# A change to a kernel

A Trainium2 kernel in raw Bass. Each change is traced through the code before it is run; then its result is given, and at the end why.

## The inputs

From the reference program:

~~~python
kernel_name = 'mk_cond_seq_d2_seqx_r2_d04e05'
~~~

The reference program's inputs, by name, type and shape:

~~~text
x: float32 [2, 2048, 512]
itok_B_34_63: int32 [2]
fside_Bx16xSxS_0: float32 [2, 16, 2048, 2048]
condB_theta: float32 [2]
condB_phi: float32 [2]
mask_Bx1xSxS_bk0: bool [2, 1, 2048, 2048]
L0_cond_W_ada: float32 [512, 1024]
L0_cond_b_ada: float32 [1024]
L0_cond_Wq: float32 [512, 512]
L0_cond_bq: float32 [512]
L0_cond_Wk: float32 [512, 512]
L0_cond_bk: float32 [512]
L0_cond_Wv: float32 [512, 512]
L0_cond_bv: float32 [512]
L0_cond_Wo: float32 [512, 512]
L0_cond_bo: float32 [512]
L0_cond_W1: float32 [512, 2048]
L0_cond_b1: float32 [2048]
L0_cond_W2: float32 [2048, 512]
L0_cond_b2: float32 [512]
L0_cond_g2: float32 [512]
L0_cond_beta2: float32 [512]
~~~

## The kernel

This version passes the check below. Parts that the changes do not touch are left out, as marked.

~~~python
import math
from contextlib import ExitStack
import numpy as np
import concourse.bass as bass
from concourse import mybir
F32 = mybir.dt.float32
F32R = mybir.dt.float32r
BF16 = mybir.dt.bfloat16
U8 = mybir.dt.uint8
I32 = mybir.dt.int32
ALU = mybir.AluOpType
ACT = mybir.ActivationFunctionType
AXIS_X = mybir.AxisListType.X
P = 128
B, S, D, F = 2, 2048, 512, 2048
H = 16
DH = D // H
DB = D // P
FB = F // P
TOK = 512
QT = TOK // P
NS = S // TOK
NU = B * NS
# ... lines 24 to 29 stand in the diff
TWO_PI_2 = float(np.float32(math.floor((2 * math.pi - TWO_PI_1) * 2**21) / 2**21))
TWO_PI_3 = 2 * math.pi - TWO_PI_1 - TWO_PI_2
ROUNDER = 1.5 * 2.0**23
SIN_MAX = 3.1415925
def chain(eng, sem, base):
    count = [0]
    def link(ins):
        count[0] += 1
        ins.then_inc(sem, 1)
        eng.wait_ge(sem, base + count[0])
# ... lines 40 to 46 stand in the diff
        freq = sb("freq", [P, 2])
        t_int = sb("t_int", [P, B], I32)
        t_f32 = sb("t_f32", [P, B])
# ... lines 50 to 57 left out
        scale1 = sb("scale1", [P, B, D])
        shift = sb("shift", [P, B, D])
# ... lines 60 to 69 left out
        std = sb("std", [P, QT])
        rstd = sb("rstd", [P, QT])
# ... lines 72 to 79 left out
        bankT = [ctx.enter_context(nc.psum_tensor(f"a_T{i}", [P, TOK], F32)) for i in range(4)]
        bankG = [ctx.enter_context(nc.psum_tensor(f"a_G{i}", [P, TOK], F32)) for i in range(4)]
        const_ready = sem("const_ready")
# ... lines 83 to 108 left out
        NG = 3 * DB
        STORES = 2 * 32 + 16
        block = ctx.enter_context(nc.Block())
# ... lines 112 to 125 stand in the diff
            sp.dma_start(t_int[:], timestep.rearrange("(o b) -> o b", o=1).to_broadcast([P, B])).then_inc(small_in, 16)
            for b in range(B):
                for c in (8 + b, 12 + b):
                    sp.dma_start(angle[:, c:c + 1], theta[b:b + 1].rearrange("(o b) -> o b", o=1).to_broadcast([P, 1]), allow_slow_non_contiguous=True).then_inc(small_in, 16)
                for c in (10 + b, 14 + b):
                    sp.dma_start(angle[:, c:c + 1], phi[b:b + 1].rearrange("(o b) -> o b", o=1).to_broadcast([P, 1]), allow_slow_non_contiguous=True).then_inc(small_in, 16)
            sp.dma_start(b_ada_all[:], b_ada.rearrange("(o n) -> o n", o=1).to_broadcast([P, 2 * D])).then_inc(small_in, 16)
            sp.dma_start(bq_col[:], bq.rearrange("(c p) -> p c", p=P), allow_slow_non_contiguous=True).then_inc(small_in, 16)
            sp.dma_start(bk_col[:], bk.rearrange("(c p) -> p c", p=P), allow_slow_non_contiguous=True).then_inc(small_in, 16)
            sp.dma_start(bv_all[:], bv.rearrange("(o n) -> o n", o=1).to_broadcast([P, D])).then_inc(small_in, 16)
# ... lines 136 to 139 left out
            sp.sem_inc(xm_stored, 16)
            sp.sem_inc(pen_stored, 16)
            for i in range(4):
                sp.sem_inc(stored[i], 16)
            with sp.Fori(0, B) as b:
                with sp.Fori(0, NS) as s:
                    u = b * NS + s
                    sp.wait_ge(xm_ready, u + 1)
                    sp.dma_start(xm_scratch[bass.ds(u, 1)].rearrange("u p n -> (u p) n"),
                                 xm[:].rearrange("p t n -> p (t n)")).then_inc(xm_stored, 16)
                    for g in range(NG):
# ... lines 151 to 159 left out
                        if g < 2 * DB:
                            to = k_parts if g < DB else q_parts
# ... lines 162 to 164 left out
                        else:
                            sp.dma_start(v_heads[bass.ds(b * H, H), :, bass.ds((s * QT + i) * DH, DH)].rearrange("h p d -> p h d"),
                                         v_out[:, i, :].rearrange("p (h d) -> p h d", h=H)).then_inc(stored[i], 16)
            for i in range(4):
                sp.wait_ge(stored[i], 16 + NU * STORES)
            sp.wait_ge(xm_stored, 16 + NU * 16)
            sp.wait_ge(pen_stored, 16 + NU * 16)
        @block.scalar
        def _(act):
            act.wait_ge(angles_ready, 1)
            nc.scalar.activation(trig[:], angle[:], ACT.Sin).then_inc(sines_ready, 1)
            act.wait_ge(sines_ready, 1)
            nc.scalar.activation(emb_sig[:], trig[:, 0:8], ACT.Sigmoid).then_inc(sines_ready, 1)
            act.sem_inc(xt_ready, 4)
            with act.Fori(0, NU) as u:
                act.wait_ge(x_used, u + 1)
                act.dma_start(xin[:].rearrange("p t n -> p t n"),
                              x[bass.ds(u, 1)].rearrange("u (t p) n -> p (u t) n", p=P)).then_inc(x_in, 16)
                act.dma_start(mask_in[:], mask[bass.ds(u, 1)].rearrange("u (t p) n -> p (u t) n", p=P)).then_inc(mask_ld, 16)
                act.wait_ge(var_ready, u + 1)
                nc.scalar.activation(std[:], mean_var[:, :, 1], ACT.Sqrt, bias=eps_a[:]).then_inc(std_ready, 1)
                act.wait_ge(mask_ld, u * 16 + 16)
                act.wait_ge(pen_stored, u * 16 + 16)
                for t in range(QT):
                    nc.scalar.activation(pen[:, t, :], mask_in[:, t, :], ACT.Copy, scale=MASKED).then_inc(pen_ready, 1)
                act.wait_ge(pen_ready, u * QT + QT)
                for c in range(DB):
                    act.wait_ge(xt_psum, u * DB + c + 1 + 4)
                    act.wait_ge(proj_ready, u * NG + 12)
                    nc.scalar.copy(xT[:, c, :], bankT[c][:]).then_inc(xt_ready, 1)
        @block.vector
        def _(dve):
            link = chain(dve, a_chain, 0)
# ... lines 198 to 220 left out
            nc.vector.tensor_copy(emb_wide[:], emb_act[:].rearrange("p (c o) -> p c o", o=1).to_broadcast([P, 8, P])).then_inc(emb_ready, 1)
            for b in range(B):
                dve.wait_ge(ada_ready, 2 * b + 1)
                nc.vector.scalar_tensor_tensor(out=scale1[:, b, :], in0=bankG[2 * b][:], scalar=1.0,
                                               in1=b_ada_all[:, 0:D], op0=ALU.add, op1=ALU.add).then_inc(ada_used, 1)
                dve.wait_ge(ada_ready, 2 * b + 2)
                nc.vector.tensor_tensor(shift[:, b, :], bankG[2 * b + 1][:], b_ada_all[:, D:2 * D], ALU.add).then_inc(ada_used, 1)
            dve.sem_inc(x_used, 1)
            dve.sem_inc(proj_used, 4)
            dve.wait_ge(ada_used, 4)
            LN_LINKS, PART_LINKS = 3, 2 * DB
            with dve.Fori(0, B) as b:
                with dve.Fori(0, NS) as s:
                    u = b * NS + s
                    link = chain(dve, ln_chain, u * LN_LINKS)
# ... lines 236 to 254 left out
                    for t in range(QT):
                        last = nc.vector.tensor_tensor(xm[:, t, :], xm[:, t, :], shift[:, bass.ds(b, 1), :].rearrange("p o n -> p (o n)"), ALU.add)
                    last.then_inc(xm_ready, 1)
                    assert link.count[0] == LN_LINKS
                    link = chain(dve, part_chain, u * PART_LINKS)
                    for g in range(NG):
# ... lines 261 to 263 left out
                        if g < 2 * DB:
                            bias, scale = (bk_col, 1.0) if g < DB else (bq_col, QSCALE)
                            nc.vector.tensor_scalar(exact[:, g % 2, :], bankG[i][:], bias[:, i:i + 1], scale, ALU.add, ALU.mult).then_inc(proj_used, 1)
                            dve.wait_ge(proj_used, u * NG + g + 5)
                            link(nc.vector.tensor_copy(part_hi[:, i, :], exact[:, g % 2, :]))
                            nc.vector.tensor_tensor(part_lo[:, i, :], exact[:, g % 2, :], part_hi[:, i, :].bitcast(F32), ALU.subtract).then_inc(staged, 1)
                        else:
                            nc.vector.tensor_tensor(v_out[:, i, :], bankG[i][:], bv_all[:], ALU.add).then_inc(proj_used, 1)
        @block.tensor
        def _(pe):
            pe.wait_ge(emb_ready, 1)
            pe.wait_ge(w_ada_in, 16)
            for b in range(B):
                for half in range(2):
                    for c in range(DB):
                        last = nc.tensor.matmul(bankG[2 * b + half][:], emb_wide[:, 2 * c + b, :],
                                                w_ada[:, c, half * D:(half + 1) * D], start=(c == 0), stop=(c == DB - 1))
# ... lines 281 to 287 stand in the diff
                pe.wait_ge(xm_ready, u + 1)
                pe.wait_ge(xt_ready, u * DB + 4)
                for c in range(DB):
                    for t in range(QT):
                        last = nc.tensor.transpose(bankT[c][:, t * P:(t + 1) * P], xm[:, t, c * P:(c + 1) * P], ident[:])
                    last.then_inc(xt_psum, 1)
                pe.wait_ge(xt_ready, u * DB + 8)
                for g in range(NG):
                    i = g % 4
                    pe.wait_ge(proj_used, u * NG + g + 1)
                    for c in range(DB):
                        if g < 2 * DB:
                            w = wk if g < DB else wq
                            last = nc.tensor.matmul(bankG[i][:], w[:, c, i * P:(i + 1) * P], xT[:, c, :], start=(c == 0), stop=(c == DB - 1))
# ... lines 302 to 318 stand in the diff
        ring = sb("ring", [P, R, S])
        keys = sb("keys", [P, 2, S], F32R)
        queries = sb("queries", [P, 2, TOK], F32R)
# ... lines 322 to 337 stand in the diff
        q_in = [sem(f"q_in{i}") for i in range(2)]
        v_in = [sem(f"v_in{i}") for i in range(2)]
# ... lines 340 to 358 stand in the diff
                it = (b * (GROUPS // B) + pair) * H + h
                for j in range(R):
                    i, hh, qt = it * R + j, j // QT, j % QT
                    sp.wait_ge(turned, i * 4 + 4)
                    sp.dma_start(ring[:, j, :], side[bass.ds(b * H + h, 1), bass.ds((pair * R + j) * P, P), :].rearrange("o q k -> (o q) k")).then_inc(bias_in[j], 16)
                    if first:
                        sp.dma_start(penb[:, j, :], pen_scratch[bass.ds(b * NS + pair * 2 + hh, 1), :, qt * S:(qt + 1) * S].rearrange("o p n -> (o p) n")).then_inc(pen_in[j], 16)
                    if j == 0:
                        sp.wait_ge(scored, it * R * CH + R * CH)
                        for n, part in enumerate((0, 1, 1, 0)):
                            sp.dma_start(keys[DH * n:DH * (n + 1), bass.ds(it % 2, 1), :].rearrange("p o n -> p (o n)").bitcast(F32),
                                         k_parts[bass.ds(b * 2 + part, 1), bass.ds(h * DH, DH), :].rearrange("o d n -> (o d) n")).then_inc(k_in, 16)
                    if qt == 2:
                        sp.wait_ge(scored, it * R * CH + (R + QT * (1 + hh)) * CH)
                        for n, part in enumerate((0, 1, 0, 1)):
                            sp.dma_start(queries[DH * n:DH * (n + 1), hh, :].bitcast(F32),
                                         q_parts[bass.ds(b * 2 + part, 1), bass.ds(h * DH, DH), bass.ds((pair * 2 + hh) * TOK, TOK)].rearrange("o d n -> (o d) n")).then_inc(q_in[hh], 16)
            with sp.Fori(0, B) as b:
                with sp.Fori(0, GROUPS // B) as pair:
# ... lines 378 to 385 stand in the diff
                with pool.Fori(0, H) as h:
                    for j in range(R):
                        pool.wait_ge(bias_in[j], (g * H + h) * 16 + 16)
                        pool.wait_ge(pen_in[j], g * 16 + 16)
                        nc.gpsimd.tensor_tensor(ring[:, j, :], ring[:, j, :], penb[:, j, :], ALU.add).then_inc(masked, 1)
        def known(v):
            return isinstance(v, int)
        def live(number, count):
            return not known(number) or 0 <= number < count
        def need(eng, s, v):
            if not known(v) or v > 0:
                eng.wait_ge(s, v)
        def trips(eng, step):
            for j in range(R):
                step(0, j)
            with eng.Fori(1, TRIPS) as it:
                for j in range(R):
                    step(it, j)
            for j in range(R):
# ... lines 405 to 422 stand in the diff
                    dve.wait_ge(scored, SCORED0 + i * CH + c + 1)
                    if c == 0:
# ... lines 425 to 459 stand in the diff
            def load_values(it, hh):
# ... lines 461 to 507 stand in the diff
                    if j == 0 and c == 0:
                        pe.wait_ge(k_in, it * 64 + 64)
# ... lines 510 to 568 stand in the diff
        wo = sb("wo", [P, DB, D])
        w1 = sb("w1", [P, DB, F])
        w2 = sb("w2", [P, FB, D])
        b1_col = sb("b1_col", [P, FB])
        b1_scaled = sb("b1_scaled", [P, FB])
        bo_all, b2_all, g2_all, beta2_all = (sb(n, [P, D]) for n in ("bo_all", "b2_all", "g2_all", "beta2_all"))
# ... lines 575 to 581 stand in the diff
        stats = sb("stats_c", [P, QT, 6])
        mean_var = sb("mean_var_c", [P, QT, 2])
        std = sb("std_c", [P, QT])
        rstd = sb("rstd_c", [P, QT])
        hn = sb("hn", [P, QT, D])
        hT = sb("hT", [P, 2, DB, TOK])
        gate = sb("gate", [P, 2, TOK])
        hidden = sb("hidden", [P, 4, TOK])
# ... lines 590 to 593 left out
        acc = [ctx.enter_context(nc.psum_tensor(f"c_acc{i}", [P, D], F32)) for i in range(QT)]
        up = [ctx.enter_context(nc.psum_tensor(f"c_up{i}", [P, TOK], F32)) for i in range(2)]
        fore = [ctx.enter_context(nc.psum_tensor(f"c_fore{i}", [P, TOK], F32)) for i in range(2)]
# ... lines 597 to 604 stand in the diff
        c_chain = sem("c_chain")
        c_var, c_std = sem("c_var"), sem("c_std")
# ... lines 607 to 617 left out
        block = ctx.enter_context(nc.Block())
        def need(eng, s, v):
            if not isinstance(v, int) or v > 0:
# ... lines 621 to 626 stand in the diff
            with eng.Fori(0, NU - 1) as u:
                for f in range(FB + 2):
# ... lines 629 to 631 left out
            for f in range(FB + 2):
                ffn(NU - 1, f)
        @block.sync
        def _(sp):
# ... lines 636 to 653 stand in the diff
        def _(pool):
            pool.wait_ge(xm_ld, 16)
            for c in range(4):
                pool.dma_start(w1[:, :, c * D:(c + 1) * D], W1.rearrange("(c p) n -> p c n", p=P)[:, :, c * D:(c + 1) * D]).then_inc(w1_in, 16)
            for c in range(4):
                pool.dma_start(w2[:, 4 * c:4 * c + 4, :], W2.rearrange("(c p) n -> p c n", p=P)[:, 4 * c:4 * c + 4, :]).then_inc(w2_in, 16)
            pool.sem_inc(y_ready, 2)
            def finish(u):
                for t in range(QT):
                    pool.wait_ge(rotated, u * QT + t + 1)
                    need(pool, y_stored[t % 2], u * 32 + (t // 2) * 16)
                    nc.gpsimd.tensor_tensor(y_out[:, t % 2, :], rot_a[:, t % 2, :], rot_b[:, t % 2, :], ALU.add).then_inc(y_ready, 1)
                    pool.wait_ge(y_ready, u * QT + t + 3)
                    pool.dma_start(out[bass.ds(u, 1), t * P:(t + 1) * P, :].rearrange("o p n -> (o p) n"),
                                   y_out[:, t % 2, :]).then_inc(y_stored[t % 2], 16)
            finish(0)
            with pool.Fori(1, NU) as u:
                finish(u)
            for i in range(2):
                pool.wait_ge(y_stored[i], NU * QT // 2 * 16)
# ... lines 674 to 684 stand in the diff
                if f >= FB - DB:
                    c = f - (FB - DB)
                    act.wait_ge(h_turned, v * DB + c + 1)
                    nc.scalar.copy(hT[:, bass.ds(v % 2, 1), c, :].rearrange("p o n -> p (o n)"), fore[c % 2][:]).then_inc(hT_ready, 1)
            def ffn(u, f):
                if f < FB:
                    act.wait_ge(up_done, u * FB + f + 1)
                    act.wait_ge(hid_ready, u * FB + f + 3)
                    nc.scalar.activation(gate[:, f % 2, :], up[f % 2][:], ACT.Sigmoid, scale=1.702,
                                         bias=b1_scaled[:, f:f + 1]).then_inc(gate_ready, 1)
            act.wait_ge(consts_ready, 1)
# ... lines 696 to 712 stand in the diff
                    nc.vector.tensor_tensor(x2_v[:, t, :], fore[t % 2][:], xm_in[:, t, :], ALU.add).then_inc(x2_ready, 1)
                if f == 8:
                    dve.wait_ge(x2_ready, v * QT + QT)
# ... lines 716 to 737 stand in the diff
                if f == 11:
                    for t in range(QT):
                        last = nc.vector.tensor_tensor(x2_v[:, t, :], x2_v[:, t, :], b2_all[:], ALU.add)
                    link(last, LINKS)
            def ffn(u, f):
                if f < FB:
                    dve.wait_ge(gate_ready, u * FB + f + 1)
                    dve.wait_ge(down_done, u * FB + f + 1)
                    nc.vector.scalar_tensor_tensor(out=hidden[:, f % 4, :], in0=up[f % 2][:], scalar=b1_col[:, f:f + 1],
                                                   in1=gate[:, f % 2, :], op0=ALU.add, op1=ALU.mult).then_inc(hid_ready, 1)
                if f == FB + 1:
                    dve.wait_ge(down_done, u * FB + FB + 4)
                    for t in range(QT):
                        nc.vector.tensor_tensor(y[:, t, :], acc[t][:], of(x2, u)[:, t, :], ALU.add).then_inc(acc_read, 1)
                    for t in range(QT):
# ... lines 753 to 757 left out
                        for k in range(2):
                            cos_k = cosines[:, bass.ds(u // NS, 1), k:k + 1].rearrange("p o n -> p (o n)")
                            sin_k = sines[:, bass.ds(u // NS, 1), k:k + 1].rearrange("p o n -> p (o n)")
                            nc.vector.tensor_scalar(to_a[:, :, k, :], pairs[:, :, k, :], cos_k, None, ALU.mult)
                            nc.vector.tensor_scalar(to_b[:, :, k, 0], pairs[:, :, k, 1], sin_k, None, ALU.mult)
                            last = nc.vector.tensor_scalar(to_b[:, :, k, 1], pairs[:, :, k, 0], sin_k, -1.0, ALU.mult, ALU.mult)
                        last.then_inc(rotated, 1)
            nc.vector.memset(eps_c[:], EPS)
            for b in range(B):
                for k in range(2):
                    nc.vector.tensor_copy(sines[:, b, k:k + 1], trig[:, 8 + 2 * k + b:9 + 2 * k + b])
                    nc.vector.tensor_copy(cosines[:, b, k:k + 1], trig[:, 12 + 2 * k + b:13 + 2 * k + b])
            dve.wait_ge(vec_in, 80)
            nc.vector.tensor_scalar(b1_scaled[:], b1_col[:], 1.702, None, ALU.mult).then_inc(consts_ready, 1)
            dve.wait_ge(consts_ready, 1)
            dve.sem_inc(hid_ready, 4)
            dve.sem_inc(acc_read, 4)
            supertiles(dve, ffn, front)
        @block.tensor
# ... lines 777 to 791 stand in the diff
                        pe.wait_ge(ctxT_ready, v * DB + DB)
                    else:
                        pe.wait_ge(x2_ready, v * QT + t - 1)
                    for c in range(DB):
                        last = nc.tensor.matmul(fore[t % 2][:], ctxT[:, c, t * P:(t + 1) * P], wo[:, c, :], start=(c == 0), stop=(c == DB - 1))
                    last.then_inc(wo_done, 1)
                elif f >= FB - DB:
# ... lines 799 to 803 left out
                    for t in range(QT):
                        last = nc.tensor.transpose(fore[c % 2][:, t * P:(t + 1) * P], hn[:, t, c * P:(c + 1) * P], ident[:])
                    last.then_inc(h_turned, 1)
            def ffn(u, f):
# ... lines 808 to 810 left out
                if f < FB:
                    pe.wait_ge(hid_ready, u * FB + f + 3)
                    for c in range(DB):
                        last = nc.tensor.matmul(up[f % 2][:], w1[:, c, f * P:(f + 1) * P], hT[:, bass.ds(u % 2, 1), c, :].rearrange("p o n -> p (o n)"),
# ... lines 815 to 825 left out
            pe.sem_inc(down_done, 4)
            pe.wait_ge(wo_in, 16)
            supertiles(pe, ffn, front)
def build(nc, a, out):
    q_parts = nc.dram_tensor("q_parts", (B * 2, D, S), F32, kind="Internal").ap()
    k_parts = nc.dram_tensor("k_parts", (B * 2, D, S), F32, kind="Internal").ap()
# ... lines 832 to 851 stand in the diff
    import numpy as _np
    import concourse.bacc as _bacc
# ... lines 854 to 857 left out
    arrays["x"] = _np.ascontiguousarray(inputs["x"]).reshape(NU, TOK, D)
    arrays["fside_Bx16xSxS_0"] = _np.ascontiguousarray(inputs["fside_Bx16xSxS_0"]).reshape(B * H, S, S)
    arrays["mask_Bx1xSxS_bk0"] = _np.ascontiguousarray(inputs["mask_Bx1xSxS_bk0"]).reshape(NU, TOK, S)
    half = D // 2
    arrays["freqs"] = _np.exp(_np.arange(half, dtype=_np.float32) * _np.float32(-math.log(10000.0) / (half - 1)))
    aps = {n: nc.dram_tensor(f"in_{n}", v.shape, _mybir.dt.from_np(v.dtype), kind="ExternalInput").ap() for n, v in arrays.items()}
    out = nc.dram_tensor("out_0", (NU, TOK, D), _mybir.dt.float32, kind="ExternalOutput").ap()
    build(nc, aps, out)
    r = _run(nc, [{f"in_{n}": v for n, v in arrays.items()}], core_ids=[0])
    return r.results[0]["out_0"].reshape(B, S, D)
~~~

## The check

Each version is built for the chip and then run in the instruction-level simulator with its race detector on. The run must end, and the outputs must be finite and agree with the reference within bounds. A version can fail by a data race, a semaphore race, a deadlock, NaN or inf, wrong values, a read of memory that it has not written, or a refusal by the build. The simulator fills memory that was never written with NaN and refuses most reads of bytes that still belong to an earlier tile.

## Change 1, to the kernel above

~~~diff
--- before.py
+++ after.py
@@ -24,6 +24,8 @@
 KB = S // P
 EPS = 1e-5
 MASKED = -3.0e38
+R = 2 * QT
+TRIPS = B * S // (R * P) * H
 QSCALE = 1.0 / math.sqrt(DH)
 NUM_STEPS, RESCALE = 100.0, 4000.0
 TWO_PI_1 = 6.28125
@@ -40,7 +42,7 @@
     link.count = count
     return link
 def phase_a(nc, sem, x, timestep, mask, theta, phi, W_ada, b_ada, Wq, bq, Wk, bk, Wv, bv, freqs,
-            q_parts, k_parts, v_heads, xm_scratch, pen_scratch, ident, sel4, trig):
+            q_parts, k_parts, v_heads, xm_scratch, pen_scratch, ident, trig):
     with ExitStack() as ctx:
         def sb(name, shape, dt=F32):
             return ctx.enter_context(nc.sbuf_tensor(name, shape, dt))
@@ -112,14 +114,9 @@
         @block.gpsimd
         def _(pool):
             nc.gpsimd.memset(ident[:], 0.0).then_inc(const_ready, 1)
-            nc.gpsimd.memset(sel4[:], 0.0).then_inc(const_ready, 1)
-            pool.wait_ge(const_ready, 2)
+            pool.wait_ge(const_ready, 1)
             nc.gpsimd.affine_select(out=ident[:], in_=ident[:], compare_op=ALU.not_equal, fill=1.0,
                                     base=0, pattern=[[-1, P]], channel_multiplier=1).then_inc(const_ready, 1)
-            for j in range(4):
-                pool.wait_ge(const_ready, 3 + j)
-                nc.gpsimd.affine_select(out=sel4[:], in_=sel4[:], compare_op=ALU.not_equal, fill=1.0,
-                                        base=-DH * j, pattern=[[-1, DH]], channel_multiplier=1).then_inc(const_ready, 1)
         @block.sync
         def _(sp):
             sp.dma_start(freq[:], freqs.rearrange("(c p) -> p c", p=P), allow_slow_non_contiguous=True).then_inc(small_in, 16)
@@ -281,7 +278,7 @@
                     last.then_inc(ada_ready, 1)
             pe.sem_inc(xt_psum, 4)
             pe.sem_inc(proj_ready, 12)
-            pe.wait_ge(const_ready, 7)
+            pe.wait_ge(const_ready, 2)
             pe.wait_ge(ada_used, 4)
             pe.wait_ge(w_in, 48)
             with pe.Fori(0, NU) as u:
@@ -302,17 +299,15 @@
                         else:
                             last = nc.tensor.matmul(bankG[i][:], xT[:, c, i * P:(i + 1) * P], wv[:, c, :], start=(c == 0), stop=(c == DB - 1))
                     last.then_inc(proj_ready, 1)
-def phase_b(nc, sem, side, q_parts, k_parts, v_heads, pen_scratch, ctx_scratch, ident, sel4):
-    R = 8
+def phase_b(nc, sem, side, q_parts, k_parts, v_heads, pen_scratch, ctx_scratch, ident, sums_all, low_all):
     CH = 2
     CW = S // CH
     N = 512
     QR = KB // 4
     GROUPS = B * S // (R * P)
-    TRIPS = GROUPS * H
     NT = TRIPS * R
     UNITS = TRIPS * 2
-    assert R == 2 * QT and QR * P == N
+    assert QR * P == N
     with ExitStack() as ctx:
         def sb(name, shape, dt=F32):
             return ctx.enter_context(nc.sbuf_tensor(name, shape, dt))
@@ -322,16 +317,12 @@
         values = sb("values", [P, 2, KB, DH])
         penb = sb("penb", [P, R, S], BF16)
         probT = sb("probT", [P, 2, KB, TOK])
-        max_part = sb("max_part", [P, R, CH])
-        neg_max = sb("neg_max", [P, R])
-        sums = sb("sums", [P, R])
-        recip = sb("recip", [P, 2, QT])
+        low_part = sb("low_part", [P, R])
+        low = sb("low", [P, R])
         ctxp = sb("ctxp", [P, TOK])
-        ctx_out = sb("ctx_out", [P, 2, QT, DH])
         scores = [ctx.enter_context(nc.psum_tensor(f"scores{i}", [P, CW], F32)) for i in range(CH)]
-        bankT = [ctx.enter_context(nc.psum_tensor(f"b_T{i}", [P, N], F32)) for i in range(2)]
+        bankT = [ctx.enter_context(nc.psum_tensor(f"b_T{i}", [P, N], F32)) for i in range(3)]
         bank_ctx = ctx.enter_context(nc.psum_tensor("bank_ctx", [P, TOK], F32))
-        bank_sum = ctx.enter_context(nc.psum_tensor("bank_sum", [P, TOK], F32))
         bias_in = [sem(f"bias_in{i}") for i in range(R)]
         pen_in = [sem(f"pen_in{i}") for i in range(R)]
         k_in = sem("k_in")
@@ -340,19 +331,18 @@
         masked = sem("masked")
         scored = sem("scored")
         added = sem("added")
-        max_ready = sem("max_ready")
+        low_kept = sem("low_kept")
         exp_done = sem("exp_done")
         turned = sem("turned")
         out_act = sem("out_act")
         out_dve = sem("out_dve")
         pv_done = sem("pv_done")
         ctx_copied = sem("ctx_copied")
-        ctx_summed = sem("ctx_summed")
-        recip_ready = sem("recip_ready")
-        ctx_normed = sem("ctx_normed")
-        ctx_stored = [sem(f"ctx_stored{i}") for i in range(2)]
+        ctx_stored = sem("ctx_stored")
         SCORED0, TURNED0, PV0 = 2 * R * CH, 4 * R, 2
         block = ctx.enter_context(nc.Block())
+        def turn_bank(t, n):
+            return bankT[(0, 1, 2, 0)[n] if t % 2 == 0 else (2, 1, 0, 2)[n]]
         @block.sync
         def _(sp):
             def load_head(b, pair, h, first):
@@ -378,8 +368,7 @@
                     load_head(b, pair, 0, True)
                     with sp.Fori(1, H) as h:
                         load_head(b, pair, h, False)
-            for i in range(2):
-                sp.wait_ge(ctx_stored[i], 16 + TRIPS * 16)
+            sp.wait_ge(ctx_stored, UNITS * 16)
         @block.gpsimd
         def _(pool):
             with pool.Fori(0, GROUPS) as g:
@@ -405,18 +394,21 @@
                 step(TRIPS, j)
         def closing(it, j):
             return it * 2 - 2 if j < QT else it * 2 - 1
+        def column(all_tiles, it, j):
+            if known(it):
+                return all_tiles[:, it, j:j + 1]
+            return all_tiles[:, bass.ds(it, 1), j:j + 1].rearrange("p o n -> p (o n)")
         @block.vector
         def _(dve):
-            dve.sem_inc(ctx_normed, 1)
-            def copy_quarter(it, j, n):
-                t, k = it * R + j - 2, (j - 2) % R
+            def copy_quarter(it, j, n, lag):
+                t, k = it * R + j - lag, (j - lag) % R
                 hh, q = k // QT, k % QT
                 if live(t, NT):
                     dve.wait_ge(turned, TURNED0 + t * 4 + n + 1)
                     if q == 0 and n == 2:
                         dve.wait_ge(pv_done, PV0 - 1 + (it * 2 if j == 2 else it * 2 + 1))
                     nc.vector.tensor_copy(probT[:, hh, QR * n:QR * (n + 1), q * P:(q + 1) * P],
-                                          bankT[n - 2][:].rearrange("p (c q) -> p c q", c=QR)).then_inc(out_dve, 1)
+                                          turn_bank(k, n)[:].rearrange("p (c q) -> p c q", c=QR)).then_inc(out_dve, 1)
             def add(it, j, c):
                 i = it * R + j
                 if live(i, NT):
@@ -425,35 +417,24 @@
                         dve.wait_ge(masked, i + 1)
                     else:
                         dve.wait_ge(added, i * CH + c)
+                        if j == 0:
+                            need(dve, low_kept, it)
                     dve.nop(nofuse=True)
                     at = ring[:, j, c * CW:(c + 1) * CW]
-                    nc.vector.tensor_tensor_reduce(out=at, in0=scores[c][:], in1=at, scale=1.0,
-                                                   scalar=max_part[:, j, c - 1:c] if c else MASKED,
-                                                   op0=ALU.add, op1=ALU.max,
-                                                   accum_out=max_part[:, j, c:c + 1]).then_inc(added, 1)
+                    nc.vector.tensor_tensor_reduce(out=at, in0=scores[c][:], in1=at, scale=-1.0,
+                                                   scalar=low_part[:, j:j + 1] if c else -MASKED,
+                                                   op0=ALU.add, op1=ALU.min,
+                                                   accum_out=low[:, j:j + 1] if c else low_part[:, j:j + 1]).then_inc(added, 1)
+            def keep_low(it, j):
+                if j == 0 and (not known(it) or it > 0):
+                    dve.wait_ge(added, it * R * CH)
+                    nc.vector.tensor_copy(low_all[:, bass.ds(it - 1, 1), :].rearrange("p o n -> p (o n)"), low[:]).then_inc(low_kept, 1)
             def step(it, j):
-                i = it * R + j
-                unit, hh = closing(it, j) + 1, 1 if j < QT else 0
-                dividing = j % QT == 1 and live(unit, UNITS)
                 add(it, j, 0)
+                keep_low(it, j)
+                copy_quarter(it, j, 3, 3)
                 add(it, j, 1)
-                if live(i, NT):
-                    dve.wait_ge(added, i * CH + CH)
-                    nc.vector.tensor_scalar(neg_max[:, j:j + 1], max_part[:, j, CH - 1:CH], -2.0, 0.5, ALU.mult, ALU.mult).then_inc(max_ready, 1)
-                copy_quarter(it, j, 2)
-                if dividing:
-                    dve.wait_ge(exp_done, i - 1)
-                    nc.vector.reciprocal(recip[:, hh, :], sums[:, hh * QT:(hh + 1) * QT]).then_inc(recip_ready, 1)
-                copy_quarter(it, j, 3)
-                if j % QT == 2:
-                    unit, hh = closing(it, j), 0 if j < QT else 1
-                    if live(unit, UNITS):
-                        dve.wait_ge(ctx_summed, unit + 2)
-                        dve.wait_ge(recip_ready, unit + 1)
-                        dve.wait_ge(ctx_stored[hh], it * 16)
-                        nc.vector.tensor_tensor(ctx_out[:, hh, :, :], bank_sum[:, 0:P].rearrange("p (t d) -> p t d", t=QT),
-                                                recip[:, hh, :].rearrange("p (t o) -> p t o", o=1).to_broadcast([P, QT, DH]),
-                                                ALU.mult).then_inc(ctx_normed, 1)
+                copy_quarter(it, j, 2, 2)
             trips(dve, step)
         @block.scalar
         def _(act):
@@ -461,47 +442,42 @@
                 batch, h = it // (TRIPS // B), it % H
                 act.dma_start(values[:, hh, :, :].rearrange("p k d -> p (k d)"),
                               v_heads[bass.ds(batch * H + h, 1)].rearrange("o p n -> (o p) n")).then_inc(v_in[hh], 16)
-            act.sem_inc(ctx_stored[0], 16)
-            act.sem_inc(ctx_stored[1], 16)
             load_values(0, 0)
             load_values(0, 1)
             def step(it, j):
                 i = it * R + j
                 if live(i - 1, NT):
-                    k = (j - 1) % R
-                    act.wait_ge(max_ready, i)
-                    nc.scalar.activation(ring[:, k, :], ring[:, k, :], ACT.Exp, bias=neg_max[:, k:k + 1],
-                                         accum_out=sums[:, k:k + 1]).then_inc(exp_done, 1)
+                    k, trip = (j - 1) % R, it if j else it - 1
+                    act.wait_ge(added, i * CH)
+                    nc.scalar.activation(ring[:, k, :], ring[:, k, :], ACT.Exp, bias=low[:, k:k + 1], scale=-1.0,
+                                         accum_out=column(sums_all, trip, k)).then_inc(exp_done, 1)
                 if live(i - 2, NT):
-                    hh, q = ((j - 2) % R) // QT, (j - 2) % QT
+                    k = (j - 2) % R
+                    hh, q = k // QT, k % QT
                     for n in (0, 1):
                         act.wait_ge(turned, TURNED0 + (i - 2) * 4 + n + 1)
                         if q == 0 and n == 0:
                             act.wait_ge(pv_done, PV0 - 1 + (it * 2 if j == 2 else it * 2 + 1))
                         nc.scalar.copy(probT[:, hh, QR * n:QR * (n + 1), q * P:(q + 1) * P],
-                                       bankT[n][:].rearrange("p (c q) -> p c q", c=QR)).then_inc(out_act, 1)
-                if j % QT == 1:
-                    unit = closing(it, j)
-                    if live(unit, UNITS):
-                        act.wait_ge(pv_done, PV0 + unit + 1)
-                        act.wait_ge(ctx_summed, unit + 1)
-                        nc.scalar.copy(ctxp[:], bank_ctx[:]).then_inc(ctx_copied, 1)
-                        if not known(it) or it < TRIPS:
-                            load_values(it, 0 if j < QT else 1)
-                if j % QT == 3:
-                    unit, hh = closing(it, j), 0 if j < QT else 1
-                    if live(unit, UNITS):
-                        trip = it - 1
-                        act.wait_ge(ctx_normed, unit + 2)
-                        act.dma_start(ctx_scratch[bass.ds((trip // H) * 2 * H + hh * H + trip % H, 1)].rearrange("o p n -> (o p) n"),
-                                      ctx_out[:, hh, :, :].rearrange("p t d -> p (t d)")).then_inc(ctx_stored[hh], 16)
+                                       turn_bank(k, n)[:].rearrange("p (c q) -> p c q", c=QR)).then_inc(out_act, 1)
+                unit, hh = closing(it, j), 0 if j < QT else 1
+                if j % QT == 1 and live(unit, UNITS):
+                    act.wait_ge(pv_done, PV0 + unit + 1)
+                    need(act, ctx_stored, unit * 16)
+                    nc.scalar.copy(ctxp[:], bank_ctx[:]).then_inc(ctx_copied, 1)
+                    if not known(it) or it < TRIPS:
+                        load_values(it, hh)
+                if j % QT == 2 and live(unit, UNITS):
+                    trip = it - 1
+                    act.wait_ge(ctx_copied, unit + 1)
+                    act.dma_start(ctx_scratch[bass.ds((trip // H) * 2 * H + hh * H + trip % H, 1)].rearrange("o p n -> (o p) n"),
+                                  ctxp[:]).then_inc(ctx_stored, 16)
             trips(act, step)
         @block.tensor
         def _(pe):
             pe.sem_inc(scored, SCORED0)
             pe.sem_inc(turned, TURNED0)
             pe.sem_inc(pv_done, PV0)
-            pe.sem_inc(ctx_summed, 1)
             def score(it, j, c):
                 i, hh, q = it * R + j, j // QT, j % QT
                 if live(i, NT):
@@ -510,59 +486,68 @@
                     if q == 0 and c == 0:
                         pe.wait_ge(q_in[hh], it * 64 + 64)
                     need(pe, added, i * CH + c - 1)
-                    for n in range(CW // N):
+                for n in range(CW // N):
+                    if n == CW // N - 1:
+                        free_before_turn(it, j, c)
+                    if live(i, NT):
                         last = nc.tensor.matmul(scores[c][:, n * N:(n + 1) * N], queries[:, hh, q * P:(q + 1) * P],
                                                 keys[:, bass.ds(it % 2, 1), c * CW + n * N:c * CW + (n + 1) * N].rearrange("p o n -> p (o n)"),
                                                 start=True, stop=True)
+                if live(i, NT):
                     last.then_inc(scored, 1)
+            def free_before_turn(it, j, c):
+                t = it * R + j - 2
+                if live(t, NT):
+                    if c == 0:
+                        pe.wait_ge(exp_done, t + 1)
+                    else:
+                        need(pe, out_dve, t * 2 - 1)
             def turn(it, j, n):
                 t, slot = it * R + j - 2, (j - 2) % R
+                for c in range(QR):
+                    if c == 2:
+                        if n == 0 and live(t, NT):
+                            need(pe, out_act, t * 2)
+                        if n == 1:
+                            copied_before_weigh(it, j)
+                        if n == 2 and live(t, NT):
+                            pe.wait_ge(out_act, t * 2 + 1)
+                    if live(t, NT):
+                        at = (QR * n + c) * P
+                        last = nc.tensor.transpose(turn_bank(slot, n)[:, c * P:(c + 1) * P], ring[:, slot, at:at + P], ident[:])
                 if live(t, NT):
-                    if n == 0:
-                        pe.wait_ge(exp_done, t + 1)
-                    if n < 2:
-                        need(pe, out_dve, t * 2 - 1 + n)
-                    else:
-                        pe.wait_ge(out_act, t * 2 - 1 + n)
-                    for c in range(QR):
-                        at = (QR * n + c) * P
-                        last = nc.tensor.transpose(bankT[n % 2][:, c * P:(c + 1) * P], ring[:, slot, at:at + P], ident[:])
                     last.then_inc(turned, 1)
+            def weighed(it, j):
+                unit = it * 2 - 2 if j < 2 else it * 2 - 1 if j < 6 else it * 2
+                return (j - 2) % QT, unit, 1 if 2 <= j < 6 else 0
+            def copied_before_weigh(it, j):
+                n, unit, hh = weighed(it, j)
+                if live(unit, UNITS):
+                    pe.wait_ge(out_act if n < 2 else out_dve, (unit * QT + QT - 1) * 2 + n % 2 + 1)
             def weigh(it, j):
-                n = (j - 2) % QT
-                unit = it * 2 - 2 if j < 2 else it * 2 - 1 if j < 6 else it * 2
-                hh = 1 if 2 <= j < 6 else 0
-                if live(unit, UNITS):
-                    if n == 0:
-                        pe.wait_ge(v_in[hh], it * 16 if j == 2 else it * 16 + 16)
-                        need(pe, ctx_copied, unit)
-                    pe.wait_ge(out_act if n < 2 else out_dve, (unit * QT + QT - 1) * 2 + n % 2 + 1)
-                    for c in range(4):
+                t = it * R + j - 2
+                n, unit, hh = weighed(it, j)
+                if live(unit, UNITS) and n == 0:
+                    pe.wait_ge(v_in[hh], it * 16 if j == 2 else it * 16 + 16)
+                    need(pe, ctx_copied, unit)
+                for c in range(4):
+                    if c == 2 and live(t, NT):
+                        need(pe, out_dve, t * 2)
+                    if live(unit, UNITS):
                         last = nc.tensor.matmul(bank_ctx[DH * c:DH * (c + 1), :], values[:, hh, QR * n + c, :],
                                                 probT[:, hh, QR * n + c, :], start=(n == 0), stop=(n == 3))
-                    if n == 3:
-                        last.then_inc(pv_done, 1)
-            def close(it, j):
-                unit = closing(it, j)
-                if live(unit, UNITS):
-                    pe.wait_ge(ctx_copied, unit + 1)
-                    pe.wait_ge(ctx_normed, unit + 1)
-                    for t in range(QT):
-                        last = nc.tensor.matmul(bank_sum[:, t * DH:(t + 1) * DH], ctxp[:, t * P:(t + 1) * P], sel4[:],
-                                                start=True, stop=True)
-                    last.then_inc(ctx_summed, 1)
+                if live(unit, UNITS) and n == 3:
+                    last.then_inc(pv_done, 1)
             def step(it, j):
                 score(it, j, 0)
                 score(it, j, 1)
                 turn(it, j, 0)
                 turn(it, j, 1)
-                if j % QT == 2:
-                    close(it, j)
                 weigh(it, j)
                 turn(it, j, 2)
                 turn(it, j, 3)
             trips(pe, step)
-def phase_c(nc, sem, ctx_scratch, xm_scratch, Wo, bo, W1, b1, W2, b2, g2, beta2, out, ident, trig):
+def phase_c(nc, sem, ctx_scratch, xm_scratch, Wo, bo, W1, b1, W2, b2, g2, beta2, out, ident, trig, sums_all, low_all):
     with ExitStack() as ctx:
         def sb(name, shape, dt=F32):
             return ctx.enter_context(nc.sbuf_tensor(name, shape, dt))
@@ -575,7 +560,10 @@
         eps_c = sb("eps_c", [P, 1])
         cosines = sb("cosines", [P, B, 2])
         sines = sb("sines", [P, B, 2])
-        ctx_in = sb("ctx_in", [P, QT, H, DH])
+        parts = sb("parts", [P, 2, 4, TOK])
+        undefined = sb("undefined", [P, H, QT])
+        recip = sb("recip", [P, H, QT])
+        recip_wide = sb("recip_wide", [P, 2, QT, P])
         xm_in = sb("xm_in", [P, QT, D])
         ctxT = sb("ctxT", [P, DB, TOK])
         x2 = sb("x2", [P, 2, QT, D])
@@ -597,8 +585,10 @@
         vec_in = sem("vec_in")
         wo_in, w1_in, w2_in = sem("wo_in"), sem("w1_in"), sem("w2_in")
         consts_ready = sem("consts_ready")
-        ctx_ld, xm_ld = sem("ctx_ld"), sem("xm_ld")
-        ctx_turned = sem("ctx_turned")
+        part_ld, xm_ld = [sem(f"part_ld{i}") for i in range(2)], sem("xm_ld")
+        parts_used = sem("parts_used")
+        wide_ready = sem("wide_ready")
+        recip_turned = sem("recip_turned")
         ctxT_ready = sem("ctxT_ready")
         wo_done = sem("wo_done")
         x2_ready = sem("x2_ready")
@@ -621,6 +611,11 @@
                 eng.wait_ge(s, v)
         def of(buffer, u):
             return buffer[:, bass.ds(u % 2, 1)].rearrange("p o t n -> p (o t) n")
+        def in_unit(all_tiles, v):
+            by_group = all_tiles[:].rearrange("p (g h) (k t) -> p g k h t", h=H, t=QT)
+            if isinstance(v, int):
+                return by_group[:, v // 2, v % 2]
+            return by_group[:, bass.ds(v // 2, 1), bass.ds(v % 2, 1)].rearrange("p g k h t -> p (g k h) t")
         def supertiles(eng, ffn, front):
             for f in range(FB):
                 front(0, f)
@@ -636,18 +631,22 @@
             def row(v):
                 return v.rearrange("(o n) -> o n", o=1).to_broadcast([P, D])
             def load(v):
-                need(sp, ctx_turned, v * DB)
-                for t in range(QT):
-                    sp.dma_start(ctx_in[:, t, :, :],
-                                 ctx_scratch[bass.ds(v * H, H), :, t * DH:(t + 1) * DH].rearrange("h p d -> p h d")).then_inc(ctx_ld, 16)
+                for c in range(DB):
+                    if isinstance(v, int) and c == 2:
+                        load_vectors()
+                    need(sp, parts_used, v * DB + c - 1)
+                    for k in range(4):
+                        sp.dma_start(parts[DH * k:DH * (k + 1), c % 2, :, :],
+                                     ctx_scratch[bass.ds(v * H + 4 * c + k, 1)].rearrange("o (g d) q -> d (o g) q", d=DH)).then_inc(part_ld[c % 2], 16)
                 need(sp, x2_ready, v * QT)
                 sp.dma_start(xm_in[:].rearrange("p t n -> p (t n)"),
                              xm_scratch[bass.ds(v, 1)].rearrange("o p n -> (o p) n")).then_inc(xm_ld, 16)
+            def load_vectors():
+                for to, v in ((bo_all, bo), (b2_all, b2), (g2_all, g2), (beta2_all, beta2)):
+                    sp.dma_start(to[:], row(v)).then_inc(vec_in, 16)
+                sp.dma_start(b1_col[:], b1.rearrange("(c p) -> p c", p=P), allow_slow_non_contiguous=True).then_inc(vec_in, 16)
             sp.dma_start(wo[:], Wo.rearrange("(c p) n -> p c n", p=P)).then_inc(wo_in, 16)
             load(0)
-            for to, v in ((bo_all, bo), (b2_all, b2), (g2_all, g2), (beta2_all, beta2)):
-                sp.dma_start(to[:], row(v)).then_inc(vec_in, 16)
-            sp.dma_start(b1_col[:], b1.rearrange("(c p) -> p c", p=P), allow_slow_non_contiguous=True).then_inc(vec_in, 16)
             with sp.Fori(1, NU) as v:
                 load(v)
         @block.gpsimd
@@ -674,11 +673,6 @@
         @block.scalar
         def _(act):
             def front(v, f):
-                if f < DB:
-                    act.wait_ge(ctx_turned, v * DB + f + 1)
-                    if f == 0:
-                        need(act, wo_done, v * QT)
-                    nc.scalar.copy(ctxT[:, f, :], fore[f % 2][:]).then_inc(ctxT_ready, 1)
                 if f == 9:
                     act.wait_ge(c_var, v + 1)
                     nc.scalar.activation(std[:], mean_var[:, :, 1], ACT.Sqrt, bias=eps_c[:]).then_inc(c_std, 1)
@@ -696,17 +690,31 @@
             supertiles(act, ffn, front)
         @block.vector
         def _(dve):
-            LINKS = 6
+            LINKS = 8
             def front(v, f):
                 def link(ins, n):
                     ins.then_inc(c_chain, 1)
                     dve.wait_ge(c_chain, v * LINKS + n)
                 x2_v = of(x2, v)
                 if f == 0:
+                    nc.vector.tensor_scalar(undefined[:], in_unit(low_all, v), 2.0, 0.0, ALU.mult, ALU.mult)
+                    link(nc.vector.reciprocal(recip[:], in_unit(sums_all, v)), 1)
+                    link(nc.vector.tensor_tensor(recip[:], recip[:], undefined[:], ALU.add), 2)
+                    need(dve, wo_done, v * QT)
+                if f < DB:
+                    need(dve, recip_turned, v * DB + f - 1)
+                    nc.vector.tensor_copy(recip_wide[:, f % 2].rearrange("p t (h d) -> p t h d", d=DH),
+                                          recip[:, 4 * f:4 * f + 4, :].rearrange("p h (t o) -> p t h o", o=1).to_broadcast([P, QT, 4, DH])).then_inc(wide_ready, 1)
+                    dve.wait_ge(part_ld[f % 2], v * 128 + (f // 2) * 64 + 64)
+                    nc.vector.tensor_reduce(ctxT[:, f, :], parts[:, f % 2].rearrange("p g q -> p q g"), AXIS_X, ALU.add).then_inc(parts_used, 1)
+                    dve.wait_ge(parts_used, v * DB + f + 1)
+                    dve.wait_ge(recip_turned, v * DB + f + 1)
+                    nc.vector.tensor_tensor(ctxT[:, f, :], fore[f % 2][:], ctxT[:, f, :], ALU.mult).then_inc(ctxT_ready, 1)
+                if f == 3:
                     dve.wait_ge(xm_ld, v * 16 + 16)
                     for t in range(QT):
                         last = nc.vector.tensor_tensor(xm_in[:, t, :], xm_in[:, t, :], bo_all[:], ALU.add)
-                    link(last, 1)
+                    link(last, 3)
                 if 4 <= f < 8:
                     t = f - 4
                     dve.wait_ge(wo_done, v * QT + t + 1)
@@ -716,22 +724,22 @@
                     dve.nop(nofuse=True)
                     for t in range(QT):
                         last = nc.vector.bn_stats(stats[:, t, :], x2_v[:, t, :])
-                    link(last, 2)
+                    link(last, 4)
                     dve.nop(nofuse=True)
                     for t in range(QT):
                         last = nc.vector.bn_aggr(mean_var[:, t, :], stats[:, t, :])
                     last.then_inc(c_var, 1)
                 if f == 9:
                     dve.wait_ge(c_std, v + 1)
-                    link(nc.vector.reciprocal(rstd[:], std[:]), 3)
+                    link(nc.vector.reciprocal(rstd[:], std[:]), 5)
                     need(dve, h_turned, v * DB)
                     for t in range(QT):
                         last = nc.vector.tensor_scalar(hn[:, t, :], x2_v[:, t, :], mean_var[:, t, 0:1], rstd[:, t:t + 1], ALU.subtract, ALU.mult)
-                    link(last, 4)
+                    link(last, 6)
                 if f == 10:
                     for t in range(QT):
                         last = nc.vector.tensor_tensor(hn[:, t, :], hn[:, t, :], g2_all[:], ALU.mult)
-                    link(last, 5)
+                    link(last, 7)
                     for t in range(QT):
                         last = nc.vector.tensor_tensor(hn[:, t, :], hn[:, t, :], beta2_all[:], ALU.add)
                     last.then_inc(hn_ready, 1)
@@ -777,15 +785,14 @@
         def _(pe):
             def front(v, f):
                 if f < DB:
-                    if f == 0:
-                        pe.wait_ge(ctx_ld, v * 64 + 64)
+                    pe.wait_ge(wide_ready, v * DB + f + 1)
                     if f < 2:
                         need(pe, hT_ready, v * DB - 1 + f)
                     else:
                         pe.wait_ge(ctxT_ready, v * DB + f - 1)
                     for t in range(QT):
-                        last = nc.tensor.transpose(fore[f % 2][:, t * P:(t + 1) * P], ctx_in[:, t, 4 * f:4 * f + 4, :].rearrange("p h d -> p (h d)"), ident[:])
-                    last.then_inc(ctx_turned, 1)
+                        last = nc.tensor.transpose(fore[f % 2][:, t * P:(t + 1) * P], recip_wide[:, f % 2, t, :], ident[:])
+                    last.then_inc(recip_turned, 1)
                 elif f < 8:
                     t = f - 4
                     if t < 2:
@@ -832,20 +839,21 @@
     v_heads = nc.dram_tensor("v_heads", (B * H, P, KB * DH), F32, kind="Internal").ap()
     xm_scratch = nc.dram_tensor("xm_scratch", (NU, P, QT * D), F32, kind="Internal").ap()
     pen_scratch = nc.dram_tensor("pen_scratch", (NU, P, QT * S), BF16, kind="Internal").ap()
-    ctx_scratch = nc.dram_tensor("ctx_scratch", (NU * H, P, QT * DH), F32, kind="Internal").ap()
+    ctx_scratch = nc.dram_tensor("ctx_scratch", (NU * H, P, TOK), F32, kind="Internal").ap()
     with ExitStack() as ctx:
         def sem(name):
             return ctx.enter_context(nc.semaphore(name))
         ident = ctx.enter_context(nc.sbuf_tensor("ident", [P, P], F32))
-        sel4 = ctx.enter_context(nc.sbuf_tensor("sel4", [P, DH], F32))
+        sums_all = ctx.enter_context(nc.sbuf_tensor("sums_all", [P, TRIPS, R], F32))
+        low_all = ctx.enter_context(nc.sbuf_tensor("low_all", [P, TRIPS, R], F32))
         trig = ctx.enter_context(nc.sbuf_tensor("trig", [P, 16], F32))
         phase_a(nc, sem, a["x"], a["itok_B_34_63"], a["mask_Bx1xSxS_bk0"], a["condB_theta"], a["condB_phi"],
                 a["L0_cond_W_ada"], a["L0_cond_b_ada"], a["L0_cond_Wq"], a["L0_cond_bq"], a["L0_cond_Wk"], a["L0_cond_bk"],
                 a["L0_cond_Wv"], a["L0_cond_bv"], a["freqs"], q_parts, k_parts, v_heads, xm_scratch, pen_scratch,
-                ident, sel4, trig)
-        phase_b(nc, sem, a["fside_Bx16xSxS_0"], q_parts, k_parts, v_heads, pen_scratch, ctx_scratch, ident, sel4)
+                ident, trig)
+        phase_b(nc, sem, a["fside_Bx16xSxS_0"], q_parts, k_parts, v_heads, pen_scratch, ctx_scratch, ident, sums_all, low_all)
         phase_c(nc, sem, ctx_scratch, xm_scratch, a["L0_cond_Wo"], a["L0_cond_bo"], a["L0_cond_W1"], a["L0_cond_b1"],
-                a["L0_cond_W2"], a["L0_cond_b2"], a["L0_cond_g2"], a["L0_cond_beta2"], out, ident, trig)
+                a["L0_cond_W2"], a["L0_cond_b2"], a["L0_cond_g2"], a["L0_cond_beta2"], out, ident, trig, sums_all, low_all)
 _VECTORS = ["itok_B_34_63", "condB_theta", "condB_phi"] + ["L0_cond_" + n for n in
             ("W_ada", "b_ada", "Wq", "bq", "Wk", "bk", "Wv", "bv", "Wo", "bo", "W1", "b1", "W2", "b2", "g2", "beta2")]
 def kernel(**inputs):
~~~

### Trace

1. Hunks in order.
- Globals `R` = 8 and `TRIPS` = 4096/1024·16 = 64.
- Phase A loses `sel4`; the `const_ready` waits become 1 and 2.
- Phase B drops `bank_sum`, `recip` and `ctx_out`, and gains a third `bankT`, `low_part`, `low`, `sums_all`, `low_all`.
- Phase B sync: one `ctx_stored` counter; `turn_bank` picks banks; DVE copies quarter 3 with lag 3.
- Phase B add now negates and takes a min; `keep_low` saves `low`.
- Phase B ACT exponentiates with scale −1 and stores `ctxp` directly.
- Phase B PE moves its waits into the middle of earlier matmul groups.
- Phase C: `parts` in two slots, reciprocals widened and transposed, DVE builds `ctxT`; `LINKS` = 8.
- `ctx_scratch` becomes (128, 128, 512); `sums_all`, `low_all` cross the phases.

2. Phase A. Pool increments `const_ready` on the memset (1), waits 1, then the select gives 2. PE waits 2. No printed line still expects 7. Closed.

3. Space. PSUM in phase B: each `scores` tensor is 4 KiB, so two take 4 banks; three `bankT` and `bank_ctx` make 8 of 8. SBUF in phase B: ring 64, keys 16, queries 4, values 4, penb 32, probT 64, ctxp 2, sums and low 4 KiB, about 191 KiB against 208. Phase C grows by about 16 KiB: `parts` 16, `recip_wide` 4, the shared pair 4, less `ctx_in` 8. Its printed tensors come to about 176 KiB; the rotation buffers are left out, but by use they are about 20 KiB.

4. Turn banks. Even tile: banks 0,1,2,0; odd tile: 2,1,0,2. The slot parity equals the tile parity since R is even, so `turn_bank(k, n)` and `turn_bank(slot, n)` agree. DVE copies at step s are (s−3, quarter 3) then (s−2, quarter 2), so `out_dve` is 2t+1 after (t,2) and 2t+2 after (t,3). `out_act` is 2t+1 and 2t+2 after (t,0) and (t,1).
- n=0 of tile t reuses the bank of (t−1,2): needs `out_dve` 2t−1. `free_before_turn` at c=1 waits exactly that.
- n=1 reuses bank 1 from (t−1,1): needs `out_act` 2t, waited in turn 0 at c==2.
- n=2 reuses the bank of (t−1,3): needs `out_dve` 2t, waited in `weigh` at c==2.
- n=3 reuses the bank of (t,0): needs `out_act` 2t+1, waited in turn 2.
For t=9: 17, 18, 18, 19, all matching. Is any wait skipped when a weigh is not live? The `c == 2 and live(t, NT)` test is outside the unit test, so it still executes at it=0.

5. Do the earlier waits make a cycle? PE in score(i,0) waits `exp_done` i−1, which is exp of tile i−2. ACT does it first in step i−1 after `added` 2(i−1). DVE reaches those adds with scores of i−2 only. PE in score(i,1) waits copy (i−3,2), the last item of DVE step i−1; its transpose was issued in PE step i−1. In `weigh`, copy (i−3,3) follows add(i,0), which needs score(i,0), already issued. Turn 2 waits ACT copy (i−2,0), after exp(i−1), which needs add(i−1,1). Every dependency points backward. At j=1 ACT waits for `pv_done` of PE's same step, but it has already copied quarters 0 and 1. No cycle.

6. `probT` reuse. At j=2 DVE and ACT wait `pv_done` 1+2·it, which is unit 2it−2 finished (2 + 2it−2 + 1). At j=6 it is 2it+2, unit 2it−1. Quarter 3 follows quarter 2 on DVE, so one wait covers both. The weigh of unit u waits on tile 4u+3, counts (4u+3)·2+1 or +2, moved to turn 1, before the matmuls. Correct for both engines.

7. `low`. Add c=0 writes `low_part[:, j]`, and c=1 waits `added` i·2+1 before using it. `keep_low` at trip it waits `added` 16·it, covering add(it−1,7,1), although 16·it+1 may already be reached; DVE issues all those increments, and the Trainium skill describes the VectorE queue as strict FIFO. Can add(it,0,1) overwrite `low[:,0]` first? It waits `low_kept` ≥ it. Can a later write meet the old exp read? The ring slot refill waits `turned` of tile i−8, which followed its exp; `masked` carries that to DVE. At it=64 `keep_low` writes row 63, so all rows are filled.

8. Values. With out = −(score+bias) and low = min out = −max, `scale=-1.0, bias=low` gives exp(s−max). Masked elements give 3e38, hence exp of about −3e38 = 0. This needs `scale` to multiply the sum before the reduction; the Trainium skill does not say. Only +1 was used before, so this stays a small doubt. `undefined` = low·2·0 is zero for ordinary rows; an all-masked row gives NaN where the removed −2·0.5 scaling also overflowed.

9. `sums_all`. At j=0 the trip is it−1 and k=7; otherwise it and j−1. All 64×8 columns get written, the last at step(64,0). `accum_out` now has a register offset in Fori, with the [P,1] shape kept. Closed.

10. `ctxp`. ACT waits `ctx_stored` unit·16 before the copy, and the store waits `ctx_copied` unit+1; only one store is in flight, so the skill's caution about two DMAs sharing a semaphore is respected. PE waits `ctx_copied` ≥ unit before restarting `bank_ctx`. SP's final wait 128·16 matches 128 stores.

11. Phase C loads. Chunk c of v needs `parts_used` 4v+c−1, the reader two chunks back. Each `part_ld` parity gains 64 per chunk, 128 per v; DVE waits v·128+(f//2)·64+64. Chunk c+2 is issued only after c was reduced, so counts do not mix. Is `vec_in` 80 reachable? `load_vectors` runs at c==2 before `need(…, 1)`, and c=0,1 need no wait, so the DVE prologue proceeds.

12. Layout. Row 32g+d of `ctxp` is partial g; `"o (g d) q -> d (o g) q"` puts head 4c+k at partitions 32k+d, and the reduce sums g. `recip_wide` columns (h d) transpose to the same partitions, tokens t·128+p. `in_unit` yields [P,16,4]: g=v//2, k=v%2, agreeing with the store index. The merge `(g k h)` has two unit dims; passing code merges a unit dim of unrelated stride in `"o d n -> (o d) n"`, so this should build.

13. Phase C order. `recip_wide[f%2]` waits `recip_turned` 4v+f−1 (transposes f−2). PE waits `wide_ready`, then `hT_ready` or `ctxT_ready` 4v+f−1 for `fore`. DVE waits `parts_used` and `recip_turned` at 4v+f+1 before multiplying; it has one PSUM input only. `ctxT` reuse waits `wo_done` 4v. Links 1 to 8 are all issued. SP's `xm_in` load needs `parts_used` only through f=1 while DVE wants it at f=3. The interleaving lines of `supertiles` are left out, but ACT, DVE and PE run the same one.

14. Weighing. No fault is found. The riskiest new access is the transpose into the shared three-bank rotation, closed by `need(pe, out_dve, t * 2)` and `pe.wait_ge(out_act, t * 2 + 1)`. The remaining doubts are the negative `scale` and the register-offset accumulator. The forecast is a pass.

Verdict before the run: it passes the check (chance of passing: 83 in 100).

### Result

The version passed the check.

## Why change 1 passed

A near version deadlocked:

~~~text
DeadlockException: Deadlock detected!
simulate(): machine quiescent with 22 timeline(s) still parked — deadlock:
  Core 0: DVE waits for SP, SP waits for DVE.
  The program has branches, so an instruction said to be still to come may never run.
  Core 0: DVE is stuck at I-3082 (TensorScalarPtr, kernel.py:776): vec_in (Sem162) is 0 and must be >= 80. SP I-2631 (DMACopy, kernel.py:645) would add 16, but comes 9 instructions after I
~~~

From that version to this one:

~~~diff
--- before.py
+++ after.py
@@ -633,4 +633,6 @@
             def load(v):
                 for c in range(DB):
+                    if isinstance(v, int) and c == 2:
+                        load_vectors()
                     need(sp, parts_used, v * DB + c - 1)
                     for k in range(4):
@@ -640,9 +642,10 @@
                 sp.dma_start(xm_in[:].rearrange("p t n -> p (t n)"),
                              xm_scratch[bass.ds(v, 1)].rearrange("o p n -> (o p) n")).then_inc(xm_ld, 16)
+            def load_vectors():
+                for to, v in ((bo_all, bo), (b2_all, b2), (g2_all, g2), (beta2_all, beta2)):
+                    sp.dma_start(to[:], row(v)).then_inc(vec_in, 16)
+                sp.dma_start(b1_col[:], b1.rearrange("(c p) -> p c", p=P), allow_slow_non_contiguous=True).then_inc(vec_in, 16)
             sp.dma_start(wo[:], Wo.rearrange("(c p) n -> p c n", p=P)).then_inc(wo_in, 16)
             load(0)
-            for to, v in ((bo_all, bo), (b2_all, b2), (g2_all, g2), (beta2_all, beta2)):
-                sp.dma_start(to[:], row(v)).then_inc(vec_in, 16)
-            sp.dma_start(b1_col[:], b1.rearrange("(c p) -> p c", p=P), allow_slow_non_contiguous=True).then_inc(vec_in, 16)
             with sp.Fori(1, NU) as v:
                 load(v)
~~~

The easiest place to break is the start of phase C. DVE's prologue stops at `dve.wait_ge(vec_in, 80)` before `supertiles(dve, ffn, front)`, and only `front` issues the `tensor_reduce` that increments `parts_used`. On SP, `load(0)` waits through `need(sp, parts_used, v * DB + c - 1)`: values -1 and 0 for chunks 0 and 1 emit no wait, but chunk 2 needs 1. The five vector DMAs therefore have to be issued before that wait.

The near version issued them after `load(0)`. SP waited for a reduce that DVE could not reach, and DVE waited for DMAs that SP had not issued. Its message shows this: `vec_in` is 0, must be at least 80, and the SP DMACopy that would add 16 is still to come.

Here `if isinstance(v, int) and c == 2:` calls `load_vectors()` ahead of the chunk-2 wait. Five DMAs of 16 give 80. Inside `sp.Fori(1, NU)` v is not an int, so they are issued once. The rule, that a producer must not sit behind a wait that its own consumer can satisfy only after it has what that producer issues, comes from the code and the message.

Elsewhere, the three-bank rotation is held by `need(pe, out_dve, t * 2 - 1)`, `need(pe, out_act, t * 2)`, `need(pe, out_dve, t * 2)` and `pe.wait_ge(out_act, t * 2 + 1)`. The build and the run accept it; no chip run is shown (not run).

The trace in hindsight. The forecast was right. Step 11 decided it: it asked whether `vec_in` 80 is reachable and closed it by the position of `load_vectors()`, the very lines the near version lacked. Step 14 nevertheless ranked the bank rotation as riskiest.

One count in step 3 is off: "about 176 KiB" for phase C's printed tensors recounts to about 173 KiB, shared tensors included, which leaves the conclusion unchanged. The waits in steps 4 to 7, 10 and 13 recount correctly.

Step 3's rotation buffers and step 13's `supertiles` order rested on left-out lines; step 12's merge rested on the passing code. The pass settles, for the build and simulator only, the negative `scale`, the register-offset accumulator and that merge.

To carry over. When a load gains a buffer-reuse wait inside its first, unrolled pass, check that every DMA of that queue that the consumer's prologue waits for is issued before the wait.
